# A change to a kernel

A Trainium2 kernel in raw Bass. Each change is traced through the code before it is run; then its result is given, and at the end why.

## The inputs

From the reference program:

~~~python
kernel_name = 'mk_audio_tower_d1_tok_audfeat768_r4_405c2b'
~~~

The reference program's inputs, by name, type and shape:

~~~text
x: float32 [4, 1024, 192]
L0_tok_w_dw: float32 [192, 1, 7]
L0_tok_b_dw: float32 [192]
L0_tok_w_pw: float32 [192, 192, 1]
L0_tok_b_pw: float32 [192]
L0_tok_gamma: float32 [192]
L0_tok_beta: float32 [192]
L0_attn_Wq: float32 [192, 192]
L0_attn_Wk: float32 [192, 192]
L0_attn_Wv: float32 [192, 192]
L0_attn_Wo: float32 [192, 192]
L0_ffn_Wg: float32 [192, 8]
L0_ffn_bg: float32 [8]
L0_ffn_W1: float32 [8, 192, 768]
L0_ffn_b1: float32 [8, 768]
L0_ffn_W2: float32 [8, 768, 192]
L0_ffn_b2: float32 [8, 192]
L0_ffn_Wv: float32 [192]
L0_ffn_bv: float32 []
L0_ffn_Wm: float32 [192]
L0_ffn_bm: float32 []
L0_ffn_Wo: float32 [2, 192]
L0_ffn_bo: float32 [192]
L0_ffn_bk_scale: float32 []
~~~

## The kernel

This version passes the check below. Parts that the changes do not touch are left out, as marked.

~~~python
from contextlib import ExitStack
import concourse.bass as bass
from concourse import mybir
P = 128
F32 = mybir.dt.float32
I32 = mybir.dt.int32
BF16 = mybir.dt.bfloat16
ALU = mybir.AluOpType
ACT = mybir.ActivationFunctionType
AX = mybir.AxisListType.X
B, S, D = 4, 1024, 192
DC = D // 2
TAPS = 7
HALO = TAPS // 2
N = S // 2
NT = N // P
TT = B * NT
NC = D // 2 + 1
NS = D // 2 - 1
HEADS, HD = 12, 16
QUAD = 32
HG = HEADS // 4
PARTS = 3
Q_PART = (0, 0, 0, 1, 1, 1, 2, 2)
K_PART = (0, 1, 2, 0, 1, 2, 0, 1)
STACK_LOADS = len(Q_PART) + 3
PAIRS = HEADS // 2
E, HID = 8, 768
HC = HID // P
SLOT_TILES = TT + E - 1
KEEP = int(N * (1.0 - 0.6))
LCH = 32
CH = N // LCH
GR = 4
SL = LCH // GR
LEVELS = CH.bit_length() - 1
GROUP_SCALE = 2.0 ** -7
ROW = D + 2
EPS_LN = 1e-5
EPS_ATTN = 2e-12
V_MAX, CLAMP = 3.0, 10.0
MAGIC = float(0x5F3759DF)
RSQRT_ROUNDS = 3
class Steps:
    def __init__(self, eng, sem):
        self.eng, self.sem, self.count = eng, sem, 0
    def mark(self, ins):
        ins.then_inc(self.sem, 1)
        self.count += 1
        return ins
    def settle(self, but=0):
        self.eng.wait_ge(self.sem, self.count - but)
    def then(self, ins):
        self.mark(ins)
        self.settle()
def ahead(eng, sem, value):
    if not (isinstance(value, int) and value <= 0):
        eng.wait_ge(sem, value)
def build(nc, t):
    with ExitStack() as ctx:
        def sb(name, shape, dt=F32):
            return ctx.enter_context(nc.sbuf_tensor(name, shape, dt))
        def sem(name):
            return ctx.enter_context(nc.semaphore(name))
        ring = [ctx.enter_context(nc.psum_tensor(f"ring{i}", [P, 2, 512], F32)) for i in range(2)]
        att = [ctx.enter_context(nc.psum_tensor(f"att{i}", [P, 512], F32)) for i in range(HG)]
        misc = ctx.enter_context(nc.psum_tensor("misc", [P, 512], F32))
        ring4 = [r[:, :, :].rearrange("p a (b n) -> p (a b) n", b=2) for r in ring]
# ... lines 69 to 78 left out
        ident = sb("ident", [P, P])
# ... lines 80 to 92 left out
        sin_n = w2[:, NT * N:2 * NT * N].rearrange("p (i n) -> p i n", n=N)
        at = 2 * NT * N
        xin = w2[0:DC, at:at + 2 * (S + 2 * HALO)].rearrange("p (c n) -> p c n", c=2)
        at += 2 * (S + 2 * HALO)
        assert at <= E * HC * D
        w1b_area = sb("w1b", [P, E * HID])
        w1b = w1b_area[0:DC + 1, :]
        stacks = w1b_area[:].bitcast(BF16).rearrange("p (s h n) -> p s h n", s=2, h=HEADS)
        q_stack, k_stack = stacks[:, 0, :, :], stacks[:, 1, :, :]
        idle = sb("idle", [P, 2 * P], BF16)
        wvrow = sb("wvrow", [P, D])
        bvcol = sb("bvcol", [P, 1])
        wof = sb("wof", [DC, D])
        scale3 = sb("scale3", [DC, 1])
        wide = sb("wide", [P, 2 * S])
        conv = wide[0:DC, :].rearrange("p (c n) -> p c n", c=2)
        pooled = sb("pooled", [DC, 2, N])
        gh = sb("gh", [P, NT, D])
        y = sb("y", [P, NT, D])
        taps = y[:].rearrange("p t d -> p (t d)")[0:DC, 0:TAPS * DC].rearrange("p (k c) -> p k c", k=TAPS)
        xn = sb("xn", [P, NT, D])
        xnT = sb("xnT", [DC + 1, 2, N])
        x2T = sb("x2T", [DC + 1, 2, N])
        q_area = sb("q_area", [DC + 1, 2 * HID])
        k_area = sb("k_area", [DC + 1, 2 * HID])
# ... lines 118 to 128 left out
        h_all = sb("h_all", [P, TT, D])
        x2_all = sb("x2_all", [P, TT, ROW])
# ... lines 131 to 152 left out
        token_row = sb("token_row", [P, TT])
        xs = [probs[:, ROW * i:ROW * i + ROW] for i in range(2)]
        at = 2 * ROW
# ... lines 156 to 173 left out
        gp = sb("gp", [P, GR, 4, 4])
        lm = [sb(f"lm{i}", [P, 4, 4]) for i in range(2)]
        size = sb("size", [P, 4])
        start = sb("start", [P, GR, 2, 2])
        sw = sb("sw", [P, 2, GR, 2, 2])
        xp = sb("xp", [P, 2, SL + 1, GR, 4])
        xx = sb("xx", [P, 2, SL + 1, GR])
        fa = sb("fa", [P, 2, SL, GR])
        fb = sb("fb", [P, 6, SL, GR])
        gg = sb("gg", [B * CH, 2, LCH])
        mask_l = sb("mask_l", [B * CH, LCH])
        f3 = wide[0:DC, 0:B * N]
        scan_tab = xn[:].rearrange("p t d -> p (t d)")[:, 0:LEVELS * P + LEVELS * 16 + B * CH + P]
        shift = [scan_tab[:, P * i:P * i + P] for i in range(LEVELS)]
        unit = [scan_tab[:, LEVELS * P + 16 * i:LEVELS * P + 16 * i + 16] for i in range(LEVELS)]
        flip = scan_tab[:, LEVELS * (P + 16):LEVELS * (P + 16) + B * CH]
        both_ways = scan_tab[0:B * CH, LEVELS * (P + 16) + B * CH:]
        def dram(name, shape, dt=F32):
            return nc.dram_tensor(name, shape, dt, kind="Internal").ap()
        part_dram = [dram(f"{n}_parts", (PARTS, HD, HEADS, N), BF16) for n in "qk"]
        xs_dram = dram("tokens_by_expert", (SLOT_TILES * P, ROW))
        ffn_dram = dram("ffn_by_token", (B * N + SLOT_TILES * P, D + 1))
        v_lanes = ffn_dram[0:B * N, D:D + 1].rearrange("(c l) one -> c (l one)", l=LCH)
        sc_dram = dram("scores_linear", (B * N,))
        s_x = sem("x_loaded")
# ... lines 199 to 239 left out
        dve_step, pool_step = sem("dve_step"), sem("pool_step")
# ... lines 241 to 243 left out
        lg_done = sem("logits_done")
# ... lines 245 to 248 left out
        mask_ready, mt_done, mt_copied = sem("mask_ready"), sem("mask_transposed"), sem("mask_t_copied")
        s_mask = sem("mask_in_lanes")
        st_done, st_copied = sem("scores_transposed"), sem("score_t_copied")
        s_sc_out, s_sc_in = sem("scores_stored"), sem("scores_spread")
# ... lines 253 to 256 left out
        s_meta, target_ready = sem("meta_loaded"), sem("targets_ready")
        dn_done, ys_copied = sem("down_done"), sem("expert_out_copied")
        w1_fetched = sem("w1_fetched")
        ys_ready, vc_ready = sem("expert_out_weighted"), sem("v_col_ready")
        s_ys = [sem(f"expert_out_stored{i}") for i in range(2)]
        s_ffn = [sem(f"ffn_loaded{b}") for b in range(B)]
        h_added = sem("ffn_added")
        s_scan, s_lane = sem("scan_tables_loaded"), sem("lanes_loaded")
        lanes_turned = sem("lanes_in_both_directions")
        lm_ready, lm_shifted = sem("lane_products_ready"), sem("lane_products_shifted")
        start_done = sem("lane_starts_done")
        frac_ready, flip_done = sem("fraction_ready"), sem("backward_fraction_flipped")
        feat_ready, s_f3, f3_ones = sem("features_ready"), sem("features_spread"), sem("f3_ones")
        ft_done, out_ready = sem("feature_rows_done"), sem("output_ready")
        block = ctx.enter_context(nc.Block())
        CONV = [(wdw, "w_dw"), (vec2, "vec2"), (ident, "ident")]
        FRONT = [(wpw, "w_pw"), (dft_c, "dft_c"), (cos_n, "cos_n"), (sin_n, "sin_n")]
        ATTN = [(gamma, "gamma"), (beta, "beta"), (wq, "wq"), (wk, "wk"), (wv, "wv"),
                (tri, "tri"), (pick, "pick"), (steps, "steps"), (ones, "ones"), (epscol, "epscol")]
        MOE = [(tri_strict, "tri_strict"), (rev, "rev"), (thr, "thr"), (tidx, "tidx"), (wgm, "wgm"),
               (wvrow, "wvrow"), (bvcol, "bvcol"), (wof, "wof"), (scale3, "scale3"), (token_row, "token_row")]
        TILE_PAIRS = (SLOT_TILES - 1) // 2
        LAST_PAIR = TILE_PAIRS - 1
        assert SLOT_TILES % 2 == 1
        FIRST_SCATTERS = TT // 2 + TT // 4
        WARM_PROJECT, WARM_EXPERTS, WARM_FEATURES = 100, 32, 18
        POOL_BATCHES = B - 1
        def order(front, project, attend):
            front(0)
            project(0)
            front(1)
            attend(0)
            project(1)
            for b in range(1, B):
                if b + 1 < B:
                    front(b + 1)
                attend(b)
                if b + 1 < B:
                    project(b + 1)
        @block.sync
        def _(sp):
            def load(dst, name, s):
                sp.dma_start(dst if isinstance(dst, bass.AP) else dst[:], t[name]).then_inc(s, 16)
            def load_x(b):
                if b > 0:
                    sp.wait_ge(tap_sums_done, 1)
                    sp.wait_ge(conv_done, 2 * b)
                sp.dma_start(xin[:, :, HALO:HALO + S], t["x"][b]).then_inc(s_x, 16)
# ... lines 305 to 313 left out
            for q in range(4):
                sp.dma_start(wo[QUAD * q:QUAD * q + HD, :, :], t["wo"][q]).then_inc(s_wo, 16)
            def front(b):
                if 0 < b < B - 1:
                    load_x(b + 1)
            def project(b):
                def store_parts(dram_, parts, ready, out):
                    for i in range(PARTS):
                        sp.wait_ge(ready[i], b + 1)
                        if b > 0 and i == 0:
                            sp.wait_ge(s_stack, 16 * STACK_LOADS * b)
                        for o in range(2):
                            sp.dma_start(dram_[i, :, 6 * o:6 * o + 6, :].rearrange("d h n -> d (h n)"),
                                         parts[i][:, o, :]).then_inc(out, 16)
# ... lines 328 to 340 left out
            def attend(b):
                pass
# ... lines 343 to 351 left out
            for rows in (slice(0, DC), slice(DC, DC + 1)):
                sp.dma_start(w1b[rows, :], t["w1b"][rows, :]).then_inc(s_w1b, 16)
            sp.wait_ge(wo_done, B)
            sp.dma_start(b2, t["b2"].to_broadcast([P, E * D])).then_inc(s_w2, 16)
            sp.wait_ge(xt_done, B)
            load(scan_tab, "scan_tab", s_scan)
# ... lines 358 to 361 left out
            sp.wait_ge(pw_done, 2 * B)
            sp.dma_start(wide[:], sc_dram[None, :].to_broadcast([P, B * N])).then_inc(s_sc_in, 16)
            sp.wait_ge(s_scatter[0], 16 * FIRST_SCATTERS)
            sp.wait_ge(s_scatter[1], 16 * (TT - FIRST_SCATTERS))
            def load_slots(i, slot):
                sp.dma_start(xs[slot], xs_dram[bass.ds(i * P, P), :]).then_inc(s_xs[slot], 16)
            def load_pair(i):
                for value, slot in ((2 * i, 1), (2 * i + 1, 0)):
                    ahead(sp, xst_done, value)
                    load_slots(value + 1, slot)
            load_slots(0, 0)
            sp.dma_start(meta[:], xs_dram[:, D:ROW].rearrange("(t p) k -> p t k", p=P)).then_inc(s_meta, 16)
            load_pair(0)
            with sp.Fori(1, TILE_PAIRS) as i:
                load_pair(i)
            sp.wait_ge(mt_copied, 1)
            sp.dma_start(mask_l[:], mask_t[:]).then_inc(s_mask, 16)
            sp.wait_ge(s_ys[0], 16 * (TILE_PAIRS + 1))
            sp.wait_ge(s_ys[1], 16 * TILE_PAIRS)
            sp.dma_start(v_raw[0:B * CH, :], v_lanes, allow_slow_non_contiguous=True).then_inc(s_lane, 16)
            sp.wait_ge(t2_done, B)
            for b in range(B):
                sp.dma_start(x2_all[:, NT * b:NT * b + NT, 0:D],
                             ffn_dram[N * b:N * b + N, 0:D].rearrange("(n p) d -> p n d", p=P)
                             ).then_inc(s_ffn[b], 16)
            sp.wait_ge(feat_ready, 1)
            sp.wait_ge(f3_ones, 1)
            for k in range(2):
                sp.dma_start(f3[k:k + 1, :], gg[:, k, :]).then_inc(s_f3, 16)
            for b in range(B):
                sp.wait_ge(out_ready, b + 1)
                sp.dma_start(t["out"][N * b:N * b + N, :].rearrange("(n p) d -> p n d", p=P),
                             h_all[:, NT * b:NT * b + NT, :]).then_inc(s_out, 16)
            sp.wait_ge(s_out, 16 * B)
        @block.gpsimd
        def _(pool):
            nc.gpsimd.memset(idle[:], 0.0).then_inc(idle_zeroed, 1)
            nc.gpsimd.memset(xin[:, :, 0:HALO], 0.0).then_inc(pool_step, 1)
            nc.gpsimd.memset(xin[:, :, HALO + S:], 0.0).then_inc(zeroed, 1)
            nc.gpsimd.memset(wo[:], 0.0).then_inc(zeroed, 1)
            nc.gpsimd.memset(va[:], 0.0).then_inc(pool_step, 1)
            pool.wait_ge(pool_step, 2)
            nc.gpsimd.memset(va[:, :, :, HD:HD + 1], 1.0).then_inc(zeroed, 1)
            def front(b):
                pass
            def project(b):
                pass
            def attend(b):
                if b == 0:
                    pool.wait_ge(s_wa, 16 * len(ATTN))
                for n in range(24 if b < POOL_BATCHES else 0):
                    pool.wait_ge(sq_done, 24 * b + n + 1)
                    diag = prob[:, n % 4, :, 0:P]
                    nc.gpsimd.tensor_tensor(diag, diag, tri[:, None, :].to_broadcast([P, 2, P]),
                                            ALU.mult).then_inc(p_ready, 1)
            order(front, project, attend)
            pool.wait_ge(s_fill, 16)
            pool.wait_ge(x2_ready, B)
            pool.wait_ge(pos_ready, 1)
            for i in range(TT):
                nc.gpsimd.indirect_dma_start(xs_dram, bass.IndirectOffsetOnAxis(pos_i[:, i:i + 1], 0),
                                             x2_all[:, i, :], None).then_inc(s_scatter[i // FIRST_SCATTERS], 16)
            pool.wait_ge(mask_ready, 1)
            nc.gpsimd.memset(f3, 0.0).then_inc(pool_step, 1)
            pool.wait_ge(pool_step, 3)
            nc.gpsimd.memset(f3[0:3, :], 1.0).then_inc(f3_ones, 1)
            def store_slots(i, slot):
                pool.wait_ge(target_ready, i + 1)
                pool.wait_ge(vc_ready, i + 1)
                nc.gpsimd.indirect_dma_start(ffn_dram, bass.IndirectOffsetOnAxis(target[slot][:], 0),
                                             ys[slot], None).then_inc(s_ys[slot], 16)
            for i in range(SLOT_TILES):
                store_slots(i, i % 2)
            for b in range(B):
                pool.wait_ge(s_ffn[b], 16)
                hb = h_all[:, NT * b:NT * b + NT, :]
                nc.gpsimd.tensor_tensor(hb, hb, x2_all[:, NT * b:NT * b + NT, 0:D], ALU.add
                                        ).then_inc(h_added, 1)
        @block.scalar
        def _(act):
            def front(b):
                for half in range(2):
                    act.wait_ge(col_done, 2 * b + half + 1)
                    if b > 0:
                        act.wait_ge(row_done, b)
                    nc.scalar.activation(gh[:, 2 * half:2 * half + 2, :], ring[0][:, half, :].rearrange(
                        "p (i n) -> p i n", i=2)[:, :, 0:D], ACT.Copy).then_inc(gh_copied, 1)
                act.wait_ge(row_done, b + 1)
                if b > 0:
                    act.wait_ge(xn_ready, b)
                nc.scalar.activation(y[:, :, 0:NC], ring4[1][:, :, 0:NC], ACT.Copy).then_inc(a_copied, 1)
            def attend(b):
                for n in range(24):
                    j = n // PAIRS
                    act.wait_ge(s_done, 24 * b + n + 1)
                    if n == 0 and b > 0:
                        act.wait_ge(den_spread, 3 * b)
                    if n >= 4 or b > 0:
                        act.wait_ge(av_done, 24 * b + n - 3)
                    w = N - P * j
                    nc.scalar.activation(prob[:, n % 4, :, 0:w], ring[n % 2][:, :, 0:w], ACT.Square,
                                         bias=ones[:, 0:1], scale=0.25).then_inc(sq_done, 1)
# ... lines 464 to 477 left out
            def project(b):
                act.wait_ge(xt_done, b + 1)
                if b > 0:
                    act.wait_ge(v_done, b)
                nc.scalar.activation(xnT[0:DC, :, :], ring[0][0:DC, :, :], ACT.Copy).then_inc(xt_copied, 1)
                if b > 0:
                    sums(b - 1)
                for s, part, ready1, ready2, rest_ready, r, out in (
# ... lines 486 to 488 left out
                    if b > 0:
                        act.wait_ge(out, 16 * 2 * PARTS * b)
                    nc.scalar.activation(part[0][:], ring[r][0:DC, :, :], ACT.Copy).then_inc(ready1, 1)
                    if r == 0:
                        act.wait_ge(v_done, b + 1)
# ... lines 494 to 515 left out
            for c in range(2):
                nc.scalar.activation(xnT[0:DC, c, :], att[c][0:DC, :], ACT.Copy).then_inc(t2_first_copied, 1)
            for b in range(1, B):
                act.wait_ge(t2_done, b + 1)
                if b >= 2:
                    act.wait_ge(lg_done, b - 1)
                nc.scalar.activation((xnT, x2T)[b % 2][0:DC, :, :], ring[b % 2][0:DC, :, :],
                                     ACT.Copy).then_inc(t2_copied, 1)
# ... lines 524 to 526 left out
            def copy_slots(i, slot):
                act.wait_ge(xst_done, i + 1)
                ahead(act, up_done, i - 1)
                nc.scalar.activation(xsT[slot][0:DC, :, :],
                                     att[slot][0:DC, 0:2 * P].rearrange("p (c n) -> p c n", c=2),
                                     ACT.Copy).then_inc(xst_copied, 1)
            def gelu(i, slot):
                act.wait_ge(up_done, i + 1)
                ahead(act, dn_done, i - 1)
                nc.scalar.activation(hT[slot].rearrange("p (a c) n -> p a (c n)", a=2),
                                     ring[slot][:, :, 0:HID // 2], ACT.Gelu_apprx_tanh).then_inc(gelu_done, 1)
            def pair(i, last=False):
                gelu(2 * i + 1, 1)
                copy_slots(2 * i + 2, 0)
                gelu(2 * i + 2, 0)
                if not last:
                    copy_slots(2 * i + 3, 1)
# ... lines 544 to 551 left out
        def _(dve):
# ... lines 553 to 576 left out
            def layernorm(src, dst):
# ... lines 578 to 593 left out
                st.settle()
            def pool(b):
                for half in range(2):
                    dve.wait_ge(pw_done, 2 * b + half + 1)
                    if b > 0:
                        dve.wait_ge(col_done, 2 * b)
# ... lines 600 to 603 left out
                    for o in range(2):
                        st.settle(but=1 - o)
                        nc.vector.tensor_scalar(pooled[:, o, part], pooled[:, o, part], vec2[:, 1, o:o + 1], 0.0,
                                                ALU.add, ALU.max).then_inc(pool_done, 1)
            def untangle(b):
                dve.wait_ge(a_copied, b + 1)
                sine = ring4[1][:, :, P:P + NS]
                st.then(nc.vector.tensor_tensor(y[:, :, D - 1:NC - 1:-1], y[:, :, 1:NC - 1], sine, ALU.add))
                st.then(nc.vector.tensor_tensor(y[:, :, 1:NC - 1], y[:, :, 1:NC - 1], sine, ALU.subtract))
                nc.vector.tensor_copy(nz[:, 0:1], y[:, 0, 0:1]).then_inc(y_done, 1)
# ... lines 614 to 626 left out
            def front(b):
                pool(b)
                if b == 0:
                    convolve(1, (0,))
                untangle(b)
                normalise(b)
                if b == 0:
                    convolve(1, (1,))
                elif b < B - 1:
                    convolve(b + 1)
# ... lines 637 to 649 left out
            def attend(b):
                if b < POOL_BATCHES:
                    return
                for n in range(24):
                    dve.wait_ge(sq_done, 24 * b + n + 1)
                    diag = prob[:, n % 4, :, 0:P]
                    nc.vector.scalar_tensor_tensor(diag, diag, 1.0, tri[:, None, :].to_broadcast([P, 2, P]),
                                                   ALU.add, ALU.mult).then_inc(p_ready_dve, 1)
            def normalise_again(b):
                layernorm(lambda i: h_all[:, NT * b + i, :], lambda i: x2_all[:, NT * b + i, 0:D])
                nc.vector.tensor_copy(nz[:, 0:1], x2_all[:, NT * b, 0:1]).then_inc(x2_ready, 1)
            def finish(b):
                dve.wait_ge(den_done, b + 1)
# ... lines 663 to 673 left out
                st.then(nc.vector.tensor_tensor(hb, hb, ring4[0][:, :, 0:D], ALU.add))
                nc.vector.tensor_copy(nz[:, 0:1], hb[:, 0, 0:1]).then_inc(attn_added, 1)
                if b != B - 2:
                    normalise_again(b)
# ... lines 678 to 684 left out
            dve.wait_ge(zeroed, 1)
            dve.wait_ge(pool_step, 1)
            convolve(0)
            order(front, project, attend)
            finish(B - 1)
            V = nc.vector
            dve.wait_ge(s_wm, 16 * len(MOE))
            dve.wait_ge(lg_done, B)
            st.then(V.tensor_copy(lg[:], misc[:, 0:16 * TT].rearrange("p (t e) -> p t e", e=16)[:, :, 0:E + 1]))
            le = lg[:, :, 0:E]
            def over(ap):
                return ap[:, :, None].to_broadcast([P, TT, E])
# ... lines 697 to 730 left out
            st.then(V.tensor_reduce(te[:], tiles, AX, ALU.add))
            V.tensor_scalar(te_i[:], te[:], float(E - 1), None, ALU.min).then_inc(te_ready, 1)
            def fetch_w1(i, slot):
                e = dve.value_load(te_i[0:1, bass.ds(i, 1)], min_val=0, max_val=E - 1)
                ahead(dve, up_done, i - 1)
                for k, w in ((0, w1a), (1, w1b)):
                    V.tensor_copy(w1_tile[slot][0:DC + k, k, :], w[0:DC + k, bass.ds(e * HID, HID)]
                                  ).then_inc(w1_fetched, 1)
# ... lines 739 to 744 left out
            dve.wait_ge(st_done, 1)
            V.tensor_copy(score_t[:], misc[0:TT, 256:256 + P]).then_inc(st_copied, 1)
            fetch_w1(0, 0)
            fetch_w1(1, 1)
            st.then(V.memset(qq[:, 0:2, :, :, :], 0.0))
            st.mark(V.memset(qq[:, 1, :, 0, 0:1], 1.0))
            st.mark(V.memset(qq[:, 0, :, 0, 1:2], 1.0))
            st.mark(V.memset(neg_pos[:, 0:1], -GROUP_SCALE))
            st.mark(V.memset(neg_pos[:, 1:2], GROUP_SCALE))
            st.then(V.tensor_scalar(wof[:], wof[:], scale3[:, 0:1], None, ALU.mult))
            dve.wait_ge(s_sc_in, 16)
            for i in range(TT):
                b = i // NT
                if i > 1:
                    st.settle(but=1)
                st.mark(V.tensor_scalar((junk, junk2)[i % 2], wide[:, N * b:N * b + N], score[:, i:i + 1], None,
                                        ALU.is_gt, ALU.add, accum_out=pos[:, i:i + 1]))
            st.settle()
            V.tensor_scalar(mask[:], pos[:], float(KEEP), None, ALU.is_lt).then_inc(mask_ready, 1)
            dve.wait_ge(mt_done, 1)
            V.tensor_copy(mask_t[:], misc[0:TT, 384:384 + P]).then_inc(mt_copied, 1)
            def copy_out(i, slot, pair):
                e = dve.value_load(te_i[0:1, bass.ds(i, 1)], min_val=0, max_val=E - 1)
# ... lines 768 to 779 left out
            def copy_pair(i):
                fetch_w1(2 * i + 2, 0)
                copy_out(2 * i, 0, i)
                fetch_w1(2 * i + 3, 1)
                copy_out(2 * i + 1, 1, i)
# ... lines 785 to 811 left out
            def times(dst, later, earlier):
                st.then(V.tensor_tensor(gp[:], later[:, :, None, :].to_broadcast([P, 4, 4, 4]),
                                        earlier.rearrange("p k j -> p j k")[:, None, :, :]
                                        .to_broadcast([P, 4, 4, 4]), ALU.mult))
                return V.tensor_reduce(dst, gp[:], AX, ALU.add)
            for g in range(1, GR):
# ... lines 818 to 821 left out
            st.then(V.tensor_scalar(size[:, 3:4].bitcast(I32), size[:, 2:3].bitcast(I32), -0.5, MAGIC,
                                    ALU.mult, ALU.add))
            V.tensor_scalar(lm[0][:], whole, size[:, 3:4], None, ALU.mult).then_inc(lm_ready, 1)
            for i in range(LEVELS):
                dve.wait_ge(lm_ready, i + 1)
                dve.wait_ge(lm_shifted, i + 1)
                shifted = misc[:, 16 * i:16 * i + 16].rearrange("p (k j) -> p k j", j=4)
                times(lm[(i + 1) % 2][:], lm[i % 2][:], shifted).then_inc(lm_ready, 1)
            dve.wait_ge(start_done, 1)
            lane_start = misc[:, 64:68]
            st.mark(V.tensor_copy(start[:, 0, :, :].rearrange("p s c -> p (s c)"), lane_start))
            st.then(V.tensor_tensor(gp[:, 0:GR - 1, :, :], gm[:, 0:GR - 1, :, :],
                                    lane_start[:, None, None, :].to_broadcast([P, GR - 1, 4, 4]), ALU.mult))
            st.then(V.tensor_reduce(start[:, 1:GR, :, :].rearrange("p g s c -> p g (s c)"),
                                    gp[:, 0:GR - 1, :, :], AX, ALU.add))
            st.mark(V.tensor_copy(sw[:, 0, :, 0, :], start[:, :, :, 0]))
            st.mark(V.tensor_scalar(sw[:, 0, :, 1, :], start[:, :, :, 1], -1.0, None, ALU.mult))
            st.mark(V.tensor_copy(sw[:, 1, :, 0, :], start[:, :, :, 1]))
            st.then(V.tensor_copy(sw[:, 1, :, 1, :], start[:, :, :, 0]))
            basis = qq[:, 1:SL + 2, :, :, :].rearrange("p l g c s -> p l (g c s)")
            for k in range(2):
                st.mark(V.tensor_tensor(xp[:, k, :, :, :].rearrange("p l g c -> p l (g c)"), basis,
                                        sw[:, k, :, :, :].rearrange("p g c s -> p (g c s)")[:, None, :]
                                        .to_broadcast([P, SL + 1, GR * 4]), ALU.mult))
# ... lines 846 to 848 left out
            new, old = xx[:, :, 1:SL + 1, :], xx[:, :, 0:SL, :]
            st.mark(V.tensor_tensor(fb[:, 0:2, :, :], new[:, ::-1, :, :], old, ALU.mult))
            st.mark(V.tensor_tensor(fb[:, 2:4, :, :], new, old, ALU.mult))
            st.then(V.tensor_tensor(fb[:, 4:6, :, :], old, old, ALU.mult))
            st.mark(V.tensor_tensor(fb[:, 4, :, :], fb[:, 4, :, :], fb[:, 5, :, :], ALU.add))
            st.mark(V.tensor_tensor(fb[:, 0, :, :], fb[:, 0, :, :], fb[:, 1, :, :], ALU.subtract))
            st.then(V.tensor_tensor(fb[:, 2, :, :], fb[:, 2, :, :], fb[:, 3, :, :], ALU.add))
            st.then(V.reciprocal(fb[:, 5, :, :], fb[:, 4, :, :]))
            st.mark(V.tensor_tensor(fa[:, 0, :, :], fb[:, 0, :, :], fb[:, 5, :, :], ALU.mult))
            V.scalar_tensor_tensor(fa[:, 1, :, :], fb[:, 2, :, :], -1.0, fb[:, 5, :, :], ALU.mult, ALU.mult
                                   ).then_inc(frac_ready, 1)
            dve.wait_ge(flip_done, 1)
            dve.wait_ge(s_mask, 16)
            flipped = misc[0:half, P:P + 2 * LCH].rearrange("p (k l g) -> p k l g", k=2, g=GR)
            cc = fb[0:half, 0:2, :, :]
            st.then(V.tensor_tensor(cc, fa[0:half, :, :, :], flipped[:, :, ::-1, ::-1], ALU.add))
            by_step = lambda ap: ap.rearrange("p g l -> p l g")
            st.mark(V.tensor_tensor(cc[:, 0, :, :], cc[:, 0, :, :], by_step(vv[0:half, :, :, 1]), ALU.subtract))
            st.then(V.tensor_scalar(cc[:, 1, :, :], cc[:, 1, :, :], 1.0, None, ALU.add))
            sq = fb[0:half, 2:4, :, :]
            den, rec = fb[0:half, 4, :, :], fb[0:half, 5, :, :]
            st.then(V.tensor_tensor(sq, cc, cc, ALU.mult))
            st.then(V.tensor_tensor(den, sq[:, 0, :, :], sq[:, 1, :, :], ALU.add))
            st.then(V.reciprocal(rec, den))
            gg4 = gg[:].rearrange("p k (g l) -> p k g l", g=GR)
            st.mark(V.tensor_tensor(gg4[:, 0, :, :], cc[:, 0, :, :].rearrange("p l g -> p g l"),
                                    rec.rearrange("p l g -> p g l"), ALU.mult))
            st.then(V.scalar_tensor_tensor(gg4[:, 1, :, :], cc[:, 1, :, :].rearrange("p l g -> p g l"), -1.0,
                                           rec.rearrange("p l g -> p g l"), ALU.mult, ALU.mult))
            st.then(V.tensor_tensor(gg[:], gg[:], mask_l[:, None, :].to_broadcast([half, 2, LCH]), ALU.mult))
            V.tensor_scalar(gg[:], gg[:], CLAMP, -CLAMP, ALU.min, ALU.max).then_inc(feat_ready, 1)
            for b in range(B):
                dve.wait_ge(ft_done, b + 1)
                dve.wait_ge(h_added, b + 1)
                hb = h_all[:, NT * b:NT * b + NT, :]
                V.tensor_tensor(hb, hb, ring4[b % 2][:, :, 0:D], ALU.add).then_inc(out_ready, 1)
        @block.tensor
        def _(pe):
            def keep_clock(n, bank=att[2]):
                for _ in range(n):
                    nc.tensor.matmul(bank[:, 0:2 * P], idle[:, 0:P], idle[:], start=True, stop=True)
            def pointwise(b):
                if b > 0:
# ... lines 892 to 899 left out
                for half in range(2):
                    if b == 0 and half == 1:
                        pe.wait_ge(tap_sums_copied, 1)
                    pe.wait_ge(conv_done, 2 * b + half + 1)
                    for o in range(2):
                        for c in range(2):
# ... lines 906 to 909 left out
            def transform(b):
                for half in range(2):
                    pe.wait_ge(pool_done, 4 * b + 2 * half + 2)
                    for i in (2 * half, 2 * half + 1):
                        for c in range(2):
# ... lines 915 to 966 left out
                def scores(n):
                    j, pr = divmod(n, PAIRS)
                    if n >= 2:
                        pe.wait_ge(sq_done, 24 * b + n - 1)
                    for h in (2 * pr, 2 * pr + 1):
                        last = nc.tensor.matmul(ring[n % 2][:, h % 2, 0:N - P * j],
                                                k_stack[:, h, P * j:P * j + P], q_stack[:, h, P * j:N],
                                                start=True, stop=True)
                    last.then_inc(s_done, 1)
# ... lines 976 to 1001 left out
            def turn(b):
                pe.wait_ge(x2_ready, b + 1)
                if b == 1:
                    pe.wait_ge(attn_added, B)
                if b >= 3:
                    pe.wait_ge(t2_copied, b - 2)
                for c in range(2):
                    dst = att[c][0:DC, :] if b == 0 else ring[b % 2][0:DC, c, :]
                    for i in range(NT):
                        last = nc.tensor.transpose(dst[:, P * i:P * i + P],
                                                   x2_all[:, NT * b + i, DC * c:DC * c + DC], ident[:])
                last.then_inc(t2_done, 1)
            def logits(b):
                for i in range(NT):
                    at = 16 * (NT * b + i)
                    for c in range(2):
                        last = nc.tensor.matmul(misc[:, at:at + E + 1],
                                                (xnT, x2T)[b % 2][0:DC + c, c, P * i:P * i + P],
                                                wgm[0:DC + c, c, :], start=(c == 0), stop=(c == 1))
                last.then_inc(lg_done, 1)
            def finish(b):
                for g in range(HG):
                    if g == 0:
                        pe.wait_ge(pre_copied, min(b + 2, B))
                    else:
                        keep_clock(5, att[g - 1])
# ... lines 1028 to 1102 left out
            nc.tensor.matmul(att[0][:, 0:P], tri_strict[:], ohf, start=True, stop=True)
            nc.tensor.matmul(att[1][:, 0:P], ones[:], ohf, start=True, stop=True).then_inc(cnt_done, 1)
            pe.wait_ge(sc_ready, 1)
            nc.tensor.transpose(misc[0:TT, 256:256 + P], score[:], ident[:]).then_inc(st_done, 1)
            def turn_slots(i, slot, loads):
                pe.wait_ge(s_xs[slot], 16 * loads)
                ahead(pe, xst_copied, i - 1)
                for c in range(2):
                    last = nc.tensor.transpose(att[slot][0:DC, P * c:P * c + P], xs[slot][:, DC * c:DC * c + DC],
                                               ident[:])
                last.then_inc(xst_done, 1)
            def up(i, slot):
                pe.wait_ge(w1_fetched, 2 * i + 2)
                pe.wait_ge(xst_copied, i + 1)
                ahead(pe, gelu_done, i - 1)
                for c in range(HC):
                    for k in range(2):
                        last = nc.tensor.matmul(ring[slot][:, c // 3, P * (c % 3):P * (c % 3) + P],
                                                w1_tile[slot][0:DC + k, k, P * c:P * c + P],
                                                xsT[slot][0:DC + k, k, :], start=(k == 0), stop=(k == 1))
                last.then_inc(up_done, 1)
            def down(i, slot):
                e = pe.value_load(te_i[0:1, bass.ds(i, 1)], min_val=0, max_val=E - 1)
                pe.wait_ge(gelu_done, i + 1)
                ahead(pe, ys_copied, i)
                for c in range(HC):
                    last = nc.tensor.matmul(att[2][:, 0:D], hT[slot][:, c, :],
                                            w2[:, bass.ds((e * HC + c) * D, D)],
                                            start=(c == 0), stop=(c == HC - 1))
                last.then_inc(dn_done, 1)
            pe.wait_ge(te_ready, 1)
            pe.wait_ge(st_copied, 1)
            pe.wait_ge(s_w2, 32)
            def expert_pair(i, last=False):
                up(2 * i + 1, 1)
                turn_slots(2 * i + 2, 0, i + 2)
                down(2 * i, 0)
                up(2 * i + 2, 0)
                if not last:
                    turn_slots(2 * i + 3, 1, i + 2)
                down(2 * i + 1, 1)
# ... lines 1144 to 1147 left out
            turn_slots(1, 1, 1)
            pe.wait_ge(mask_ready, 1)
            nc.tensor.transpose(misc[0:TT, 384:384 + P], mask[:], ident[:]).then_inc(mt_done, 1)
            expert_pair(0)
            with pe.Fori(1, TILE_PAIRS - 1) as i:
                expert_pair(i)
            expert_pair(LAST_PAIR, last=True)
            down(SLOT_TILES - 1, 0)
            pe.wait_ge(ys_copied, SLOT_TILES)
            pe.wait_ge(s_scan, 16)
            pe.wait_ge(s_lane, 16)
            nc.tensor.matmul(misc[:, 256:256 + LCH], both_ways, v_raw[0:B * CH, :], start=True, stop=True
                             ).then_inc(lanes_turned, 1)
            for i in range(LEVELS):
                pe.wait_ge(lm_ready, i + 1)
                at = misc[:, 16 * i:16 * i + 16]
                nc.tensor.matmul(at, shift[i], lm[i % 2][:].rearrange("p i j -> p (i j)"), start=True, stop=False)
                nc.tensor.matmul(at, ident[:], unit[i], start=False, stop=True).then_inc(lm_shifted, 1)
            pe.wait_ge(lm_ready, LEVELS + 1)
            nc.tensor.matmul(misc[:, 64:68], shift[0], lm[LEVELS % 2][:, :, 0], start=True, stop=False)
            nc.tensor.matmul(misc[:, 64:68], ident[:], unit[0][:, 0:16:4], start=False, stop=True
                             ).then_inc(start_done, 1)
            keep_clock(WARM_FEATURES)
            pe.wait_ge(frac_ready, 1)
            nc.tensor.matmul(misc[0:B * CH, P:P + 2 * LCH], flip, fa[:].rearrange("p k l g -> p (k l g)"),
                             start=True, stop=True).then_inc(flip_done, 1)
            keep_clock(WARM_FEATURES)
            pe.wait_ge(feat_ready, 1)
            keep_clock(WARM_FEATURES)
            pe.wait_ge(s_f3, 32)
            for b in range(B):
                if b >= 2:
                    pe.wait_ge(out_ready, b - 1)
                for i in range(NT):
                    last = nc.tensor.matmul(ring4[b % 2][:, i, 0:D],
                                            f3[:, N * b + P * i:N * b + P * i + P], wof[:],
                                            start=True, stop=True)
                last.then_inc(ft_done, 1)
def layouts(inp, np):
    a = {k: np.asarray(v) for k, v in inp.items()}
    def chunked(w):
        return np.ascontiguousarray(w.reshape(2, DC, -1).transpose(1, 0, 2))
    o = {}
    o["x"] = np.ascontiguousarray(a["x"].reshape(B, S, 2, DC).transpose(0, 3, 2, 1))
    o["w_dw"] = chunked(a["L0_tok_w_dw"][:, 0, :])
    o["vec2"] = np.ascontiguousarray(np.stack([a["L0_tok_b_dw"].reshape(2, DC).T, a["L0_tok_b_pw"].reshape(2, DC).T], 1))
    o["w_pw"] = chunked(a["L0_tok_w_pw"][:, :, 0].T)
    o["gamma"] = np.ascontiguousarray(np.broadcast_to(a["L0_tok_gamma"], (P, D)))
    o["beta"] = np.ascontiguousarray(np.broadcast_to(a["L0_tok_beta"], (P, D)))
    def by_dim(w):
        return w.T.reshape(D, 2, PAIRS, HD).transpose(0, 1, 3, 2).reshape(D, D)
# ... lines 1199 to 1232 left out
    wgm[:DC, :, :E] = chunked(a["L0_ffn_Wg"])
    wgm[:DC, :, E] = a["L0_ffn_Wm"].reshape(2, DC).T
    wgm[DC, 1, :E] = a["L0_ffn_bg"]
    wgm[DC, 1, E] = a["L0_ffn_bm"]
    o["wgm"] = wgm
    w1 = a["L0_ffn_W1"].reshape(E, 2, DC, HID).transpose(1, 2, 0, 3).reshape(2, DC, E * HID)
    o["w1a"] = np.ascontiguousarray(w1[0])
    o["w1b"] = np.concatenate([w1[1], a["L0_ffn_b1"].reshape(1, E * HID)], 0)
    o["w2"] = np.ascontiguousarray(a["L0_ffn_W2"].reshape(E, HC, P, D).transpose(2, 0, 1, 3).reshape(P, -1))
    o["b2"] = np.ascontiguousarray(a["L0_ffn_b2"].reshape(1, -1))
    o["wvrow"] = np.ascontiguousarray(np.broadcast_to(a["L0_ffn_Wv"], (P, D)))
    o["bvcol"] = np.ascontiguousarray(np.broadcast_to(a["L0_ffn_bv"], (P, 1)))
    o["wof"] = np.concatenate([a["L0_ffn_Wo"], a["L0_ffn_bo"][None, :], np.zeros((DC - 3, D), f)], 0)
    o["scale3"] = np.ascontiguousarray(np.broadcast_to(a["L0_ffn_bk_scale"], (DC, 1)))
    return o
def kernel(**inputs):
    import numpy as np
    import concourse.bacc as bacc
    from concourse.bass_utils import run_bass_kernel_spmd as run
    nc = bacc.Bacc("TRN2", target_bir_lowering=False, num_devices=1)
    arrays, t = {}, {}
    for name, a in layouts(inputs, np).items():
        arrays[f"in_{name}"] = a
        t[name] = nc.dram_tensor(f"in_{name}", a.shape, mybir.dt.from_np(a.dtype), kind="ExternalInput").ap()
    t["out"] = nc.dram_tensor("out_0", (B * N, D), F32, kind="ExternalOutput").ap()
    build(nc, t)
    r = run(nc, [arrays], core_ids=[0])
    return r.results[0]["out_0"].reshape(B, N, D)
~~~

## The check

Each version is built for the chip and then run in the instruction-level simulator with its race detector on. The run must end, and the outputs must be finite and agree with the reference within bounds. A version can fail by a data race, a semaphore race, a deadlock, NaN or inf, wrong values, a read of memory that it has not written, or a refusal by the build. The simulator fills memory that was never written with NaN and refuses most reads of bytes that still belong to an earlier tile.

## Change 1, to the kernel above

~~~diff
--- before.py
+++ after.py
@@ -102,8 +102,8 @@
         idle = sb("idle", [P, 2 * P], BF16)
         wvrow = sb("wvrow", [P, D])
         bvcol = sb("bvcol", [P, 1])
-        wof = sb("wof", [DC, D])
-        scale3 = sb("scale3", [DC, 1])
+        scale3 = sb("scale3", [P, 1])
+        onecol = sb("onecol", [P, 1])
         wide = sb("wide", [P, 2 * S])
         conv = wide[0:DC, :].rearrange("p (c n) -> p c n", c=2)
         pooled = sb("pooled", [DC, 2, N])
@@ -182,7 +182,14 @@
         fb = sb("fb", [P, 6, SL, GR])
         gg = sb("gg", [B * CH, 2, LCH])
         mask_l = sb("mask_l", [B * CH, LCH])
-        f3 = wide[0:DC, 0:B * N]
+        wof = wide[:, 0:NT * D]
+        lane_rows = x2T[0:B * CH, 0, 0:2 * P].rearrange("p (k m) -> p k m", k=2)
+        lane_q = x2T[0:B * CH, 0, 2 * P:2 * P + 4]
+        mask_q = x2T[0:B * CH, 1, 0:P].rearrange("p (q l) -> p q l", q=4)
+        by_q = x2T[0:B * CH, 1, P:3 * P].rearrange("p (k q l) -> p k q l", k=2, q=4)
+        f_rows = xp[:].rearrange("p k l g c -> p (k l g c)")[:, 0:P]
+        sums_of = [ring[0][:, 0, :], ring[0][:, 1, :], ring[1][:, 0, :], ring[1][:, 1, :],
+                   att[0], att[1], att[2], misc]
         scan_tab = xn[:].rearrange("p t d -> p (t d)")[:, 0:LEVELS * P + LEVELS * 16 + B * CH + P]
         shift = [scan_tab[:, P * i:P * i + P] for i in range(LEVELS)]
         unit = [scan_tab[:, LEVELS * P + 16 * i:LEVELS * P + 16 * i + 16] for i in range(LEVELS)]
@@ -260,26 +267,26 @@
         ys_ready, vc_ready = sem("expert_out_weighted"), sem("v_col_ready")
         s_ys = [sem(f"expert_out_stored{i}") for i in range(2)]
         s_ffn = [sem(f"ffn_loaded{b}") for b in range(B)]
-        h_added = sem("ffn_added")
         s_scan, s_lane = sem("scan_tables_loaded"), sem("lanes_loaded")
         lanes_turned = sem("lanes_in_both_directions")
         lm_ready, lm_shifted = sem("lane_products_ready"), sem("lane_products_shifted")
         start_done = sem("lane_starts_done")
         frac_ready, flip_done = sem("fraction_ready"), sem("backward_fraction_flipped")
-        feat_ready, s_f3, f3_ones = sem("features_ready"), sem("features_spread"), sem("f3_ones")
-        ft_done, out_ready = sem("feature_rows_done"), sem("output_ready")
+        s_wof, s_rows = sem("feature_weights_loaded"), sem("row_tables_loaded")
+        feat_ready, rows_done, rows_copied = sem("features_ready"), sem("features_in_rows"), sem("feature_rows_copied")
+        ft_done, out_ready = sem("feature_terms_done"), sem("output_ready")
         block = ctx.enter_context(nc.Block())
         CONV = [(wdw, "w_dw"), (vec2, "vec2"), (ident, "ident")]
         FRONT = [(wpw, "w_pw"), (dft_c, "dft_c"), (cos_n, "cos_n"), (sin_n, "sin_n")]
         ATTN = [(gamma, "gamma"), (beta, "beta"), (wq, "wq"), (wk, "wk"), (wv, "wv"),
                 (tri, "tri"), (pick, "pick"), (steps, "steps"), (ones, "ones"), (epscol, "epscol")]
         MOE = [(tri_strict, "tri_strict"), (rev, "rev"), (thr, "thr"), (tidx, "tidx"), (wgm, "wgm"),
-               (wvrow, "wvrow"), (bvcol, "bvcol"), (wof, "wof"), (scale3, "scale3"), (token_row, "token_row")]
+               (wvrow, "wvrow"), (bvcol, "bvcol"), (onecol, "onecol"), (scale3, "scale3"), (token_row, "token_row")]
         TILE_PAIRS = (SLOT_TILES - 1) // 2
         LAST_PAIR = TILE_PAIRS - 1
         assert SLOT_TILES % 2 == 1
         FIRST_SCATTERS = TT // 2 + TT // 4
-        WARM_PROJECT, WARM_EXPERTS, WARM_FEATURES = 100, 32, 18
+        WARM_PROJECT, WARM_EXPERTS, WARM_FEATURES, WARM_ROWS = 100, 32, 14, 10
         POOL_BATCHES = B - 1
         def order(front, project, attend):
             front(0)
@@ -376,6 +383,9 @@
                 load_pair(i)
             sp.wait_ge(mt_copied, 1)
             sp.dma_start(mask_l[:], mask_t[:]).then_inc(s_mask, 16)
+            sp.dma_start(wof, t["wof"]).then_inc(s_wof, 16)
+            sp.wait_ge(lg_done, B)
+            sp.dma_start(x2T[0:B * CH, 0, 0:2 * P + 4], t["row_tab"]).then_inc(s_rows, 16)
             sp.wait_ge(s_ys[0], 16 * (TILE_PAIRS + 1))
             sp.wait_ge(s_ys[1], 16 * TILE_PAIRS)
             sp.dma_start(v_raw[0:B * CH, :], v_lanes, allow_slow_non_contiguous=True).then_inc(s_lane, 16)
@@ -384,12 +394,8 @@
                 sp.dma_start(x2_all[:, NT * b:NT * b + NT, 0:D],
                              ffn_dram[N * b:N * b + N, 0:D].rearrange("(n p) d -> p n d", p=P)
                              ).then_inc(s_ffn[b], 16)
-            sp.wait_ge(feat_ready, 1)
-            sp.wait_ge(f3_ones, 1)
-            for k in range(2):
-                sp.dma_start(f3[k:k + 1, :], gg[:, k, :]).then_inc(s_f3, 16)
             for b in range(B):
-                sp.wait_ge(out_ready, b + 1)
+                sp.wait_ge(out_ready, 2 * b + 2)
                 sp.dma_start(t["out"][N * b:N * b + N, :].rearrange("(n p) d -> p n d", p=P),
                              h_all[:, NT * b:NT * b + NT, :]).then_inc(s_out, 16)
             sp.wait_ge(s_out, 16 * B)
@@ -421,10 +427,6 @@
             for i in range(TT):
                 nc.gpsimd.indirect_dma_start(xs_dram, bass.IndirectOffsetOnAxis(pos_i[:, i:i + 1], 0),
                                              x2_all[:, i, :], None).then_inc(s_scatter[i // FIRST_SCATTERS], 16)
-            pool.wait_ge(mask_ready, 1)
-            nc.gpsimd.memset(f3, 0.0).then_inc(pool_step, 1)
-            pool.wait_ge(pool_step, 3)
-            nc.gpsimd.memset(f3[0:3, :], 1.0).then_inc(f3_ones, 1)
             def store_slots(i, slot):
                 pool.wait_ge(target_ready, i + 1)
                 pool.wait_ge(vc_ready, i + 1)
@@ -432,11 +434,6 @@
                                              ys[slot], None).then_inc(s_ys[slot], 16)
             for i in range(SLOT_TILES):
                 store_slots(i, i % 2)
-            for b in range(B):
-                pool.wait_ge(s_ffn[b], 16)
-                hb = h_all[:, NT * b:NT * b + NT, :]
-                nc.gpsimd.tensor_tensor(hb, hb, x2_all[:, NT * b:NT * b + NT, 0:D], ALU.add
-                                        ).then_inc(h_added, 1)
         @block.scalar
         def _(act):
             def front(b):
@@ -751,7 +748,7 @@
             st.mark(V.memset(qq[:, 0, :, 0, 1:2], 1.0))
             st.mark(V.memset(neg_pos[:, 0:1], -GROUP_SCALE))
             st.mark(V.memset(neg_pos[:, 1:2], GROUP_SCALE))
-            st.then(V.tensor_scalar(wof[:], wof[:], scale3[:, 0:1], None, ALU.mult))
+            st.settle()
             dve.wait_ge(s_sc_in, 16)
             for i in range(TT):
                 b = i // NT
@@ -827,6 +824,15 @@
                 dve.wait_ge(lm_shifted, i + 1)
                 shifted = misc[:, 16 * i:16 * i + 16].rearrange("p (k j) -> p k j", j=4)
                 times(lm[(i + 1) % 2][:], lm[i % 2][:], shifted).then_inc(lm_ready, 1)
+                dve.wait_ge(s_ffn[i], 16)
+                hb = h_all[:, NT * i:NT * i + NT, :]
+                st.mark(V.tensor_tensor(hb, hb, x2_all[:, NT * i:NT * i + NT, 0:D], ALU.add))
+            dve.wait_ge(s_wof, 16)
+            dve.wait_ge(s_rows, 16)
+            dve.wait_ge(s_mask, 16)
+            st.mark(V.tensor_scalar(wof, wof, scale3[:, 0:1], None, ALU.mult))
+            st.mark(V.tensor_tensor(mask_q, mask_l[:, None, :].to_broadcast([B * CH, 4, LCH]),
+                                    lane_q[:, :, None].to_broadcast([B * CH, 4, LCH]), ALU.mult))
             dve.wait_ge(start_done, 1)
             lane_start = misc[:, 64:68]
             st.mark(V.tensor_copy(start[:, 0, :, :].rearrange("p s c -> p (s c)"), lane_start))
@@ -858,7 +864,6 @@
             V.scalar_tensor_tensor(fa[:, 1, :, :], fb[:, 2, :, :], -1.0, fb[:, 5, :, :], ALU.mult, ALU.mult
                                    ).then_inc(frac_ready, 1)
             dve.wait_ge(flip_done, 1)
-            dve.wait_ge(s_mask, 16)
             flipped = misc[0:half, P:P + 2 * LCH].rearrange("p (k l g) -> p k l g", k=2, g=GR)
             cc = fb[0:half, 0:2, :, :]
             st.then(V.tensor_tensor(cc, fa[0:half, :, :, :], flipped[:, :, ::-1, ::-1], ALU.add))
@@ -875,13 +880,18 @@
                                     rec.rearrange("p l g -> p g l"), ALU.mult))
             st.then(V.scalar_tensor_tensor(gg4[:, 1, :, :], cc[:, 1, :, :].rearrange("p l g -> p g l"), -1.0,
                                            rec.rearrange("p l g -> p g l"), ALU.mult, ALU.mult))
-            st.then(V.tensor_tensor(gg[:], gg[:], mask_l[:, None, :].to_broadcast([half, 2, LCH]), ALU.mult))
-            V.tensor_scalar(gg[:], gg[:], CLAMP, -CLAMP, ALU.min, ALU.max).then_inc(feat_ready, 1)
+            st.then(V.tensor_scalar(gg[:], gg[:], CLAMP, -CLAMP, ALU.min, ALU.max))
+            V.tensor_tensor(by_q, gg[:, :, None, :].to_broadcast([half, 2, 4, LCH]),
+                            mask_q[:, None, :, :].to_broadcast([half, 2, 4, LCH]), ALU.mult
+                            ).then_inc(feat_ready, 1)
+            dve.wait_ge(rows_done, 1)
+            V.tensor_scalar(f_rows, misc[:, 0:P], onecol[:, 0:1], None, ALU.add).then_inc(rows_copied, 1)
             for b in range(B):
                 dve.wait_ge(ft_done, b + 1)
-                dve.wait_ge(h_added, b + 1)
-                hb = h_all[:, NT * b:NT * b + NT, :]
-                V.tensor_tensor(hb, hb, ring4[b % 2][:, :, 0:D], ALU.add).then_inc(out_ready, 1)
+                for i in range(2):
+                    hb = h_all[:, NT * b + 2 * i:NT * b + 2 * i + 2, :]
+                    V.tensor_tensor(hb, hb, sums_of[2 * b + i][:, 0:2 * D].rearrange("p (t d) -> p t d", d=D),
+                                    ALU.add).then_inc(out_ready, 1)
         @block.tensor
         def _(pe):
             def keep_clock(n, bank=att[2]):
@@ -1159,30 +1169,34 @@
             nc.tensor.matmul(misc[:, 256:256 + LCH], both_ways, v_raw[0:B * CH, :], start=True, stop=True
                              ).then_inc(lanes_turned, 1)
             for i in range(LEVELS):
+                at = misc[:, 16 * i:16 * i + 16]
+                nc.tensor.matmul(at, ident[:], unit[i], start=True, stop=False)
                 pe.wait_ge(lm_ready, i + 1)
-                at = misc[:, 16 * i:16 * i + 16]
-                nc.tensor.matmul(at, shift[i], lm[i % 2][:].rearrange("p i j -> p (i j)"), start=True, stop=False)
-                nc.tensor.matmul(at, ident[:], unit[i], start=False, stop=True).then_inc(lm_shifted, 1)
+                nc.tensor.matmul(at, shift[i], lm[i % 2][:].rearrange("p i j -> p (i j)"), start=False, stop=True
+                                 ).then_inc(lm_shifted, 1)
+            nc.tensor.matmul(misc[:, 64:68], ident[:], unit[0][:, 0:16:4], start=True, stop=False)
             pe.wait_ge(lm_ready, LEVELS + 1)
-            nc.tensor.matmul(misc[:, 64:68], shift[0], lm[LEVELS % 2][:, :, 0], start=True, stop=False)
-            nc.tensor.matmul(misc[:, 64:68], ident[:], unit[0][:, 0:16:4], start=False, stop=True
+            nc.tensor.matmul(misc[:, 64:68], shift[0], lm[LEVELS % 2][:, :, 0], start=False, stop=True
                              ).then_inc(start_done, 1)
             keep_clock(WARM_FEATURES)
             pe.wait_ge(frac_ready, 1)
             nc.tensor.matmul(misc[0:B * CH, P:P + 2 * LCH], flip, fa[:].rearrange("p k l g -> p (k l g)"),
                              start=True, stop=True).then_inc(flip_done, 1)
-            keep_clock(WARM_FEATURES)
+            keep_clock(WARM_ROWS)
             pe.wait_ge(feat_ready, 1)
-            keep_clock(WARM_FEATURES)
-            pe.wait_ge(s_f3, 32)
-            for b in range(B):
-                if b >= 2:
-                    pe.wait_ge(out_ready, b - 1)
-                for i in range(NT):
-                    last = nc.tensor.matmul(ring4[b % 2][:, i, 0:D],
-                                            f3[:, N * b + P * i:N * b + P * i + P], wof[:],
-                                            start=True, stop=True)
-                last.then_inc(ft_done, 1)
+            for k in range(2):
+                last = nc.tensor.matmul(misc[:, 0:P], lane_rows[:, k, :],
+                                        by_q[:, k, :, :].rearrange("p q l -> p (q l)"),
+                                        start=(k == 0), stop=(k == 1))
+            last.then_inc(rows_done, 1)
+            pe.wait_ge(rows_copied, 1)
+            for i in range(2):
+                for b in range(B):
+                    rows = slice(QUAD * b, QUAD * b + QUAD)
+                    last = nc.tensor.matmul(sums_of[2 * b + i][:, 0:2 * D], f_rows[rows, :],
+                                            wof[rows, 2 * D * i:2 * D * i + 2 * D], start=True, stop=True)
+                    if i == 1:
+                        last.then_inc(ft_done, 1)
 def layouts(inp, np):
     a = {k: np.asarray(v) for k, v in inp.items()}
     def chunked(w):
@@ -1242,8 +1256,16 @@
     o["b2"] = np.ascontiguousarray(a["L0_ffn_b2"].reshape(1, -1))
     o["wvrow"] = np.ascontiguousarray(np.broadcast_to(a["L0_ffn_Wv"], (P, D)))
     o["bvcol"] = np.ascontiguousarray(np.broadcast_to(a["L0_ffn_bv"], (P, 1)))
-    o["wof"] = np.concatenate([a["L0_ffn_Wo"], a["L0_ffn_bo"][None, :], np.zeros((DC - 3, D), f)], 0)
-    o["scale3"] = np.ascontiguousarray(np.broadcast_to(a["L0_ffn_bk_scale"], (DC, 1)))
+    wof = np.zeros((B, QUAD, NT, D), f)
+    for i in range(NT):
+        wof[:, 2 * i:2 * i + 2, i, :] = a["L0_ffn_Wo"]
+    wof[:, 2 * NT, :, :] = a["L0_ffn_bo"]
+    o["wof"] = wof.reshape(P, NT * D)
+    o["onecol"] = (p % QUAD == 2 * NT).astype(f)[:, None]
+    row = QUAD * (m // CH) + 2 * (m % CH // 4)
+    o["row_tab"] = np.concatenate([p[None, :] == row[:, None] + k for k in range(2)]
+                                  + [m[:, None] % 4 == np.arange(4)[None, :]], 1).astype(f)
+    o["scale3"] = np.ascontiguousarray(np.broadcast_to(a["L0_ffn_bk_scale"], (P, 1)))
     return o
 def kernel(**inputs):
     import numpy as np
~~~

### Trace

1. Hunks in order.
   - `wof`/`scale3`: `wof` leaves its own tensor, `scale3` becomes `[P, 1]`, and `onecol` is new.
   - Views: `wof` is `wide[:, 0:768]`. `lane_rows`, `lane_q`, `mask_q`, `by_q` lie in `x2T`, and `f_rows` in `xp`. `sums_of` names eight PSUM banks.
   - Semaphores: `h_added`, `s_f3`, `f3_ones` go; `s_wof`, `s_rows`, `rows_done`, `rows_copied` come. `onecol` takes `wof`'s place in `MOE`.
   - SP: loads `wof` and `row_tab`; the `f3` spread goes; output waits become `2 * b + 2`.
   - Pool: `f3` memsets and the FFN adds go.
   - DVE: the early `wof` scale goes; FFN adds, the scale and `mask_q` enter after or inside the level loop; the tail uses `by_q`, `f_rows`, `sums_of`.
   - PE: identity matmuls move ahead of the `lm_ready` waits; row matmuls replace the per-tile ones.
   - `layouts`: new `wof`, `onecol`, `row_tab`, `scale3`.

2. Does the `wof` load overwrite `wide` while scores are compared? The comparisons read `wide` up to column 2047. `st.settle()` follows, then `mask_ready`, PE's transpose, and DVE's `mt_copied`. SP waits `mt_copied` before the load. The scaling waits `s_wof`, 16. Ordered.

3. Does `row_tab` collide in `x2T`? The printed reader is `logits` for odd `b`, last at `b = 3`; SP waits `lg_done` at `B`. The load fills row 0 columns 0 to 259; `mask_q` is row 1, columns 0 to 127, and `by_q` row 1, columns 128 to 383, inside 512. Aliases made in left-out lines cannot be judged. DVE waits `s_rows` and `s_mask` before `mask_q`, so the table and mask have landed.

4. Can SP and DVE block each other? SP passes `s_ys` at 16*12 and 16*11... with TT = 16 and E = 8, SLOT_TILES = 23, TILE_PAIRS = 11, so 12 even and 11 odd stores; correct. Those stores depend on DVE work before the level loop. SP then issues `s_ffn[0..3]`. CH = 16, so LEVELS = 4, matching B; `s_ffn[i]` covers all four batches. No cycle.

5. Do removed waits lose an order? `h_added` protected the last add; now both adds are on DVE, and the first is marked and settled by later `st.then` calls. `scatter` reads of `x2_all` finish before SP passes its `s_scatter` waits. `out_ready` rises twice per batch, so `2 * b + 2` covers both halves.

6. Are the row matmuls shaped right? `lane_rows[:, k, :]` is [64, 128] and `by_q[:, k]` flattens to [64, 128], giving `misc[:, 0:128]`. For lane m = 37: batch 2, c = 5, row 64 + 2 = 66, q = 1, so tokens go to columns 32 to 63 of tile 1. Row 32*b + 2*i + k agrees with the new `wof`, and `onecol` at row 32*b + 8 supplies the bias. `f_rows` uses 128 of 288 columns of `xp`, already consumed. The definitions of `p` and `m` are partly left out.

7. Do the row tiles share a bank? For i = 0 the banks are `sums_of[0,2,4,6]`, for i = 1 `[1,3,5,7]`: eight different ones. Starts 0, 32, 64, 96 are legal row positions. `misc` is the last, written after `rows_copied`, so DVE has read it. While DVE adds one batch's banks PE writes others. Earlier users of `ring` and `att` were drained through `ys_copied`, `gelu_done` and `xst_copied`. `by_q`'s tensor_tensor has three free dims and SBUF operands; the `f_rows` op has one PSUM input.

8. Do the reordered accumulations stay correct? Group i: identity with `start=True`, then shift with `start=False` into the same 16 columns. No other start in `misc` falls between them, so the written-bits survive; level 3 ends at column 63 and the last group is 64:68. Sums are unchanged.

9. What now orders the hoisted identity matmul against DVE's reads of `misc`? Before, every PE write there followed `pe.wait_ge(lm_ready, i + 1)`. Level by level now:
   - Level 0: after `lm_ready` 1, the shift matmul raises `lm_shifted` to 1. DVE passes `dve.wait_ge(lm_shifted, 1)` and `times(...)` reads `shifted`, `misc[:, 0:16]`, over all 128 partitions.
   - PE continues at once: `nc.tensor.matmul(at, ident[:], unit[1], start=True, stop=False)` writes `misc[:, 16:32]`, on all partitions. Its `lm_ready` wait, for 2, stands after this matmul. `lm_ready` 2 is what DVE raises once that read's product has been reduced.
   - Level 2: PE writes 32:48 while DVE may read 16:32. Level 3: 48:64 against 32:48.
   - After the loop: the identity matmul to 64:68 precedes `pe.wait_ge(lm_ready, 5)`, while DVE may read 48:64.
   The bytes differ, yet `misc` is [P, 512] F32, exactly one 2 KiB bank, and both sides span every quadrant. The Trainium skill's PSUM page says a TensorE write and a VectorE read in one bank and quadrant at the same time raise a collision, disjoint columns included, and that software must guard by bank.

10. Could another line separate them? Between the shift matmul of level i and the identity of level i + 1, PE has no wait. DVE's read starts only from the shift's completion, just when the identity matmul is next on PE. `unit[i]` and `ident` are long since loaded, so nothing delays it. No line orders the pair. The same holds at level 0: the identity matmul follows `lanes_turned` without a wait, and DVE's consumer of 256:288 is in left-out lines; the finding does not need it.

11. Weighing. Data placement, counts, shapes and deadlock checks close. The hoisted identity matmuls lose the only order between PE writes and DVE reads of bank `misc`, four times. Numbers would stay right, so the forecast fault is a PSUM bank conflict met first at level 1's identity matmul or earlier. The doubt is whether the detector counts disjoint columns in one bank; the check's list of races includes bank conflicts.

Verdict before the run: it fails with a data race (chance of passing: 27 in 100).

### Result

The version failed with a data race.

~~~text
PsumBankConflict: PSUM bank conflict (core 0): DVE READ(misc) and the earlier PE WRITE(misc) both use PSUM bank 7, partitions 0-31, and nothing orders them: the earlier instruction is PE instruction #1825 and engine DVE is only synchronized with PE instructions through #1824.
Prior Instruction I-4949 :  PE Matmult out=[dt.float32@misc_set:[[512, 128], [1, 16]]] in=[dt.float32@xn_set+512:[[768, 128], [1, 16]], dt.float32@ident_set:[[128, 128], [1, 128]]] start_tensor_calc=True stop_tensor_calc=False tile_size=(128, 128) tile_position=(0, 0) 
Current Instruction I-2494 : DVE TensorScalarPtr wait:S[lanes_in_both_directions]>=1 out=[dt.float32@v2_set:[[32, 64], [1, 32]]] in=[dt.float32@misc_set+256:[[512, 64], [1, 32]], dt.float32@bvcol_set:[[1, 64], [1, 1]], -3] op0=AluOpType.add reverse0=False op1=AluOpType.max reverse1=False apply_transpose=False is_tensor_scalar_addr=False is_scalar_tensor_tensor=False is_tensor_tensor_scan=False negate_second_output=False  update:S[dve_step]++1
~~~

## Trying a fix

Steps 9 and 10 found it; the message shows level 0: PE's identity matmul #1825, misc columns 0:16, bank 7, against DVE's read from column 256, synchronized through #1824 (likely the lanes_turned matmul). Alternating att[0] and att[1] separates all five hoisted matmuls from DVE's reads.

~~~diff
--- before.py
+++ after.py
@@ -823,5 +823,5 @@
                 dve.wait_ge(lm_ready, i + 1)
                 dve.wait_ge(lm_shifted, i + 1)
-                shifted = misc[:, 16 * i:16 * i + 16].rearrange("p (k j) -> p k j", j=4)
+                shifted = att[i % 2][:, 16 * i:16 * i + 16].rearrange("p (k j) -> p k j", j=4)
                 times(lm[(i + 1) % 2][:], lm[i % 2][:], shifted).then_inc(lm_ready, 1)
                 dve.wait_ge(s_ffn[i], 16)
@@ -835,5 +835,5 @@
                                     lane_q[:, :, None].to_broadcast([B * CH, 4, LCH]), ALU.mult))
             dve.wait_ge(start_done, 1)
-            lane_start = misc[:, 64:68]
+            lane_start = att[LEVELS % 2][:, 64:68]
             st.mark(V.tensor_copy(start[:, 0, :, :].rearrange("p s c -> p (s c)"), lane_start))
             st.then(V.tensor_tensor(gp[:, 0:GR - 1, :, :], gm[:, 0:GR - 1, :, :],
@@ -1170,12 +1170,12 @@
                              ).then_inc(lanes_turned, 1)
             for i in range(LEVELS):
-                at = misc[:, 16 * i:16 * i + 16]
+                at = att[i % 2][:, 16 * i:16 * i + 16]
                 nc.tensor.matmul(at, ident[:], unit[i], start=True, stop=False)
                 pe.wait_ge(lm_ready, i + 1)
                 nc.tensor.matmul(at, shift[i], lm[i % 2][:].rearrange("p i j -> p (i j)"), start=False, stop=True
                                  ).then_inc(lm_shifted, 1)
-            nc.tensor.matmul(misc[:, 64:68], ident[:], unit[0][:, 0:16:4], start=True, stop=False)
+            nc.tensor.matmul(att[LEVELS % 2][:, 64:68], ident[:], unit[0][:, 0:16:4], start=True, stop=False)
             pe.wait_ge(lm_ready, LEVELS + 1)
-            nc.tensor.matmul(misc[:, 64:68], shift[0], lm[LEVELS % 2][:, :, 0], start=False, stop=True
+            nc.tensor.matmul(att[LEVELS % 2][:, 64:68], shift[0], lm[LEVELS % 2][:, :, 0], start=False, stop=True
                              ).then_inc(start_done, 1)
             keep_clock(WARM_FEATURES)
~~~

Each identity matmul now writes the bank DVE is not reading; for levels 2 and 3 and the start group the preceding lm_ready wait retires that bank's previous read. PE's xst_copied waits in up cover ACT's last reads of att[0] and att[1], and keep_clock uses att[2]. PE next writes misc after frac_ready. No space or count changes. The remaining risk is a left-out reader of att, an alias in x2T, or a later fault in the new row path that this one hid. Chance of passing: 84 in 100.

The patched version passed the check.

The run confirms that with the five groups in `att[0]` and `att[1]` no conflict, other race or wrong value is reported, and that the hidden row path passes too; the patched version was not run on a chip. It cures the fault without a new wait, and the identity matmuls stay ahead of `lm_ready`. It gives up nothing of the change.

## Why change 1 failed

Before the change, `pe.wait_ge(lm_ready, i + 1)` stood ahead of both matmuls of each level, so DVE's earlier read of `misc` came first. For level 0 this rests in part on left-out lines: the read of columns 256 to 287 and some of the DVE lines between it and the first `lm_ready` are not printed.

The rule that decides the case is that a TensorE write and a VectorE read of one PSUM bank and quadrant need an order even where the columns are disjoint. The message and the Trainium skill's PSUM page both state it. By that page an overlapping pair raises `PSUM_COLLISION` and mostly corrupts the read, so a run on a chip would be harmed where the two overlap (not run).

The trace in hindsight. Steps 9 and 10 decided it: the hoisted identity matmul has no wait, and `misc` is a single bank. Step 10 covered level 0, resting on a left-out DVE line; the result shows that read and names this pair first.

Step 9, "every PE write there followed `pe.wait_ge(lm_ready, i + 1)`": the `both_ways` matmul wrote `misc` with no such wait; it held for the level loop's matmuls. Step 11, "four times": with level 0 it is five, namely levels 0 to 3 and the 64:68 group. Step 11, "the check's list of races includes bank conflicts": the check as printed names data races and semaphore races but no bank conflicts; the run reported this one as a data race. Step 11, "Numbers would stay right": that can hold only where the two accesses do not overlap, since by the same PSUM page a colliding read mostly returns wrong data on a chip.

The doubt whether disjoint columns of one bank count is settled: they do. The failing run stopped at level 0, so no message shows the conflicts of levels 1 to 3 and the start group; they follow from the printed lines.

To carry over. When a matmul is hoisted above a semaphore wait, check which reads and writes by VectorE or ScalarE in the same PSUM bank and quadrant that wait ordered, even where the columns are disjoint.
